# A change to a kernel

A Trainium2 kernel in raw Bass. Each change is traced through the code before it is run; then its result is given, and at the end why.

## The kernel

This version passes the check below. Parts that the changes do not touch are left out, as marked.

~~~python
import numpy as np
import concourse.bass as bass
from concourse import mybir
from contextlib import ExitStack
F32 = mybir.dt.float32
I32 = mybir.dt.int32
I16 = mybir.dt.int16
ALU = mybir.AluOpType
ACT = mybir.ActivationFunctionType
AX = mybir.AxisListType
N, E, D = 6250, 206250, 64
D_EDGE = 32
P = 128
NT = -(-N // P)
NPAD = P * NT
# ... lines 16 to 21 stand in the diff
NO_NODE = 16384
MAX_PASSES = N // W + 1
BIG = 1.0e30
LN_EPS = BN_EPS = 1e-5
ROW0 = D + 2
# ... lines 27 to 33 stand in the diff
    with ctx:
        def sb(name, shape, dt=F32):
            return ctx.enter_context(nc.sbuf_tensor(name, shape, dt))
        def ps(name, shape):
            return ctx.enter_context(nc.psum_tensor(name, shape, F32))
        def sem(name):
            return ctx.enter_context(nc.semaphore(name))
        def dram(name, shape, dt=F32):
            return nc.dram_tensor(name, shape, dt, kind="Internal").ap()
        h0_rows = dram("h0_rows", (NPAD, ROW0))
        h_rows = [dram(f"h_rows{i}", (NPAD, D)) for i in range(3)]
        win_rows = [dram(f"win_rows{i}", (NROWS, D)) for i in range(2)]
# ... lines 46 to 52 stand in the diff
        arena = sb("arena", [P, NT * ST0])
        state = arena[:, :].rearrange("p (t f) -> p t f", f=ST0)
        cat = arena[:, 0:NT * 2 * D].rearrange("p (t f) -> p t f", f=2 * D)
        y1t = arena[:, 0:NPAD]
        hT = sb("hT", [P, NPAD])
        ident = sb("ident", [P, P])
        ones = sb("ones", [P, P])
        col = sb("col", [P, 8, NT])
        w1_sb = sb("w1_sb", [D, 2 * D])
        w2_sb = sb("w2_sb", [2 * D, D])
        wsd_sb = sb("wsd_sb", [D + 1, 2 * D])
        wv_sb = sb("wv_sb", [2 * D, D])
        bv_sb = sb("bv_sb", [P, D])
        par = sb("par", [P, 8])
# ... lines 67 to 73 stand in the diff
        base = sb("base", [1, C], I32)
# ... lines 75 to 82 stand in the diff
        lhs = sb("lhs", [W + D_EDGE, 2, EC])
        off_window = sb("off_window", [W, 2, EC])
# ... lines 85 to 94 stand in the diff
        ps_a = ps("ps_a", [P, 512])
        ps_b = ps("ps_b", [P, 512])
        banks = [ps_t[:, 4 * i:4 * i + 4, :].rearrange("p a b -> p (a b)") for i in range(4)]
        def iota_rows():
            return iota_row[:, 1, :].rearrange("p (o w) -> p o w", o=1).to_broadcast([P, G, W])
        def per_edge(a):
            return a.rearrange("p (g o) -> p g o", o=1).to_broadcast([P, G, W])
        def per_node(a):
            return a.rearrange("p (t o) -> p t o", o=1).to_broadcast([P, NT, D])
        def node_rows(table, width):
            return table[0:NPAD, 0:width].rearrange("(p t) f -> p t f", t=NT)
        s_load = sem("s_load")
        s_vec = sem("s_vec")
        s_act = sem("s_act")
        s_pool = sem("s_pool")
# ... lines 110 to 116 stand in the diff
            counts[which.name] = counts.get(which.name, 0) + by
            return counts.get(which.name, 0)
        def at(which):
            return counts.get(which.name, 0)
        def link(eng, ins):
            eng.wait_ge(s_vec, bump(s_vec, ins))
        with nc.Block() as block:
            @block.sync
            def _(sp):
                def load(dst, src):
                    bump(s_load, sp.dma_start(dst, src), 16)
                load(x[:, :, :], x_in.rearrange("(p t) f -> p t f", t=NT))
                load(src_sb[:, :], src_c)
                load(arena[:, 0:T].bitcast(I32), dst_c)
                load(hT[0:C, 0:EC].bitcast(I32), dst_r)
                with nc.allow_non_contiguous_dma("a value per partition"):
                    load(par[:, 0:1], b1.rearrange("(p o) -> p o", o=1))
                    load(par[:, 1:2], gamma1.rearrange("(p o) -> p o", o=1))
                    load(par[:, 2:3], beta1.rearrange("(p o) -> p o", o=1))
                    load(par[0:D, 3:4], b2.rearrange("(p o) -> p o", o=1))
                    load(par[0:D, 4:5], gamma2.rearrange("(p o) -> p o", o=1))
                    load(par[0:D, 5:6], beta2.rearrange("(p o) -> p o", o=1))
                    load(par[:, 6:7], beta.rearrange("(p o) -> p o", o=1).to_broadcast([P, 1]))
                    load(par[:, 7:8], eps.rearrange("(p o) -> p o", o=1).to_broadcast([P, 1]))
# ... lines 141 to 143 left out
                load(wsd_sb[0:D, D:2 * D], w_e[D + D_EDGE:2 * D + D_EDGE, :])
                load(wsd_sb[D:D + 1, D:2 * D], b_e.rearrange("(o f) -> o f", o=1))
                for j in range(2):
                    load(win[W:W + D_EDGE, j, :], w_e[D:D + D_EDGE, :])
                load(wv_sb[:, :], w_v)
                load(bv_sb[:, :], b_v.rearrange("(o f) -> o f", o=1).to_broadcast([P, D]))
            @block.gpsimd
            def _(pool):
                pool.memset(ident[:, :], 0.0).then_inc(s_pool, 1)
                pool.wait_ge(s_pool, 1)
                pool.affine_select(out=ident[:, :], in_=ident[:, :], compare_op=ALU.not_equal, fill=1.0,
                                   base=0, pattern=[[-1, P]], channel_multiplier=1).then_inc(s_pool, 1)
                pool.iota(iota_row[:, 0, :], pattern=[[1, W]], base=0, channel_multiplier=0,
                          allow_small_or_imprecise_dtypes=True).then_inc(s_pool, 1)
                pool.iota(iota_col[:, 0:1], pattern=[[0, 1]], base=0, channel_multiplier=1,
                          allow_small_or_imprecise_dtypes=True).then_inc(s_pool, 1)
                pool.wait_ge(s_pool, 4)
            @block.vector
# ... lines 162 to 168 stand in the diff
            @block.vector
            def _(dve):
                dst, dstf, real = hT[0:C, 0:EC].bitcast(I32), hT[0:C, 2048:2048 + EC], hT[0:C, 4096:4096 + EC]
                link(dve, dve.tensor_copy(dstf, dst))
                link(dve, dve.tensor_reduce(stat[0:C, 0:1], dstf, AX.X, ALU.min))
                link(dve, dve.tensor_scalar(real, dstf, float(N), None, ALU.is_lt))
                link(dve, dve.tensor_tensor(real, dstf, real, ALU.mult))
                link(dve, dve.tensor_reduce(stat[0:C, 2:3], real, AX.X, ALU.max))
                link(dve, dve.tensor_tensor(stat[0:C, 1:2], stat[0:C, 2:3], stat[0:C, 0:1], ALU.subtract))
                counts["spans known"] = at(s_vec)
                link(dve, dve.tensor_scalar(rel16[0:C, :], dstf, stat[0:C, 0:1], None, ALU.subtract))
                counts["rows relative"] = at(s_vec)
                dve.wait_ge(s_spans, 16)
                link(dve, dve.tensor_copy(base0[0:1, :], spans[0:1, :, 0]))
                link(dve, dve.tensor_reduce(stat[0:1, 4:5], spans[0:1, :, 1], AX.X, ALU.max))
# ... lines 184 to 186 left out
                link(dve, dve.tensor_scalar(passes[0:1, 1:2], passes[0:1, 0:1], 1.0, None, ALU.add))
                link(dve, dve.tensor_copy(dcol[:, 0:T], arena[:, 0:T].bitcast(I32)))
                link(dve, dve.tensor_tensor(
                    dcol[:, 0:T].rearrange("p (c g) -> p c g", g=G),
                    dcol[:, 0:T].rearrange("p (c g) -> p c g", g=G),
                    spans[:, :, 0:1].to_broadcast([P, C, G]), ALU.subtract))
            @block.sync
            def _(sp):
                sp.wait_ge(s_vec, counts["spans known"])
                sp.dma_start(span_d, stat[0:C, 0:2]).then_inc(s_store, 16)
                sp.wait_ge(s_store, 16)
                sp.dma_start(spans[:, :, :], span_d.rearrange("(o c) f -> o c f", o=1)
# ... lines 199 to 207 stand in the diff
                link(dve, dve.memset(arena[:, :], 0.0))
                link(dve, dve.memset(state[:, :, S_MAX:S_MAX + 1], -BIG))
                counts["zeroed"] = at(s_vec)
            @block.sync
            def _(sp):
                sp.wait_ge(s_vec, counts["zeroed"])
                bump(s_store, sp.dma_start(node_rows(state0, ST0), state), 16)
                bump(s_store, sp.dma_start(state0[NPAD:NROWS, :], state[:, 0, :]), 16)
                for table in sums + win_rows:
                    bump(s_store, sp.dma_start(node_rows(table, D), tmp[:, :, :]), 16)
                    bump(s_store, sp.dma_start(table[NPAD:NROWS, :], tmp[:, 0, :]), 16)
                sp.wait_ge(s_store, at(s_store))
        def layernorm_relu():
            mean, var = col[:, 0, :], col[:, 1, :]
            with nc.Block() as block:
                @block.vector
                def _(dve):
                    link(dve, dve.tensor_reduce(mean, x[:, :, :], AX.X, ALU.add))
                    link(dve, dve.tensor_scalar(mean, mean, 1.0 / D, None, ALU.mult))
                    link(dve, dve.tensor_tensor(h[:, :, :], x[:, :, :], per_node(mean), ALU.subtract))
                    link(dve, dve.tensor_tensor(tmp[:, :, :], h[:, :, :], h[:, :, :], ALU.mult))
                    link(dve, dve.tensor_reduce(var, tmp[:, :, :], AX.X, ALU.add))
                    link(dve, dve.tensor_scalar(var, var, 1.0 / D, LN_EPS, ALU.mult, ALU.add))
                    counts["variance"] = at(s_vec)
# ... lines 232 to 236 left out
                def _(act):
                    act.wait_ge(s_vec, counts["variance"])
                    bump(s_act, act.activation(var, var, ACT.Sqrt))
        def transpose_nodes(rows, width, to):
            first, done = at(s_pe), at(s_vec)
            by_node = to.rearrange("f (p t) -> f t p", t=NT)
            starts = list(range(0, NT, 4))
            with nc.Block() as block:
                @block.tensor
                def _(pe):
                    for n, t0 in enumerate(starts):
                        if n >= 2:
                            pe.wait_ge(s_vec, done + n - 1)
                        for t in range(t0, min(t0 + 4, NT)):
                            last = pe.transpose(banks[n % 2][0:width, (t - t0) * P:(t - t0 + 1) * P],
# ... lines 252 to 262 left out
        def project(weights, rows_in, to, bias, gamma, shift, width, stats):
            pe0, act0 = at(s_pe), at(s_act)
            mv, scale = bna[0:width, 0:2], bna[0:width, 2:3]
# ... lines 266 to 290 left out
            with nc.Block() as block:
                @block.vector
                def _(dve):
                    dve.wait_ge(s_act, at(s_act) + 1)
                    link(dve, dve.reciprocal(scale, scale))
                    link(dve, dve.tensor_tensor(scale, scale, gamma, ALU.mult))
                    link(dve, dve.tensor_tensor(bna[0:width, 3:4], mv[:, 0:1], scale, ALU.mult))
                    link(dve, dve.tensor_tensor(bna[0:width, 4:5], shift, bna[0:width, 3:4], ALU.subtract))
                    counts["affine"] = at(s_vec)
                @block.scalar
                def _(act):
                    bump(s_act, act.activation(scale, scale, ACT.Sqrt))
                    act.wait_ge(s_vec, counts["affine"])
                    bump(s_act, act.activation(to, to, ACT.Relu, scale=scale, bias=bna[0:width, 4:5]))
                    act.wait_ge(s_act, at(s_act))
        def store_rows(pairs):
            with nc.Block() as block:
                @block.sync
                def _(sp):
                    for table, rows in pairs:
                        bump(s_store, sp.dma_start(table, rows), 16)
                    sp.wait_ge(s_store, at(s_store))
        def load_rows(rows, table):
            with nc.Block() as block:
                @block.sync
                def _(sp):
# ... lines 317 to 326 stand in the diff
        def start_counts(eng, *names):
            for name in names:
                eng.sem_inc(e[name], START[name])
        def start_windows():
            with nc.Block() as block:
                @block.vector
                def _(dve):
                    bump(s_vec, dve.tensor_copy(base[:, :], base0[:, :]))
                    bump(s_vec, dve.tensor_copy(iota_row[:, 1, :], iota_row[:, 0, :]))
                    link(dve, dve.tensor_copy(iota_col[:, 1:2], iota_col[:, 0:1]))
        def next_windows():
            with nc.Block() as block:
                @block.vector
                def _(dve):
                    dve.tensor_scalar(base[:, :], base[:, :], float(W), float(N), ALU.add, ALU.min)
                    dve.tensor_scalar(iota_row[:, 1, :], iota_row[:, 1, :], float(W), None, ALU.add)
                    dve.tensor_scalar(iota_col[:, 1:2], iota_col[:, 1:2], float(W), None, ALU.add)
        def over_windows(one_pass):
            start_windows()
            n = nc.values_load(passes[0:1, 1:2], min_val=1, max_val=MAX_PASSES)
# ... lines 347 to 364 stand in the diff
                    for t in range(G):
                        pool.indirect_dma_start(
# ... lines 367 to 524 stand in the diff
        def sum_pass(table, total):
            with nc.Block() as block:
                @block.gpsimd
                def _(pool):
                    gather_chunks(pool, table, D)
# ... lines 530 to 553 stand in the diff
                            dve.tensor_tensor(st_out[:, 0:D], st_in[:, 0:D], ps_a[0:W, 0:D],
# ... lines 555 to 563 stand in the diff
            act.dma_start(st_in[:, 0:D], rows).then_inc(e["state"], 16)
            act.wait_ge(e["merged"], done("merged", k))
            act.dma_start(rows, st_out[:, 0:D]).then_inc(e["stored"], 16)
            act.wait_ge(e["stored"], k * 16 + 16)
        def message_pass():
            with nc.Block() as block:
                @block.gpsimd
                def _(pool):
# ... lines 572 to 622 stand in the diff
                            dve.tensor_tensor(weighted[:, :, :], g[:, j, :, 0:D], ps_x[:, 0:G, :],
                                              ALU.add).then_inc(e["score"], 1)
                            dve.wait_ge(e["state"], k * 16 + 16)
                            dve.wait_ge(e["summed"], done("summed", k))
                            dve.tensor_tensor(st_out[:, 0:D], st_in[:, 0:D], ps_a[0:W, 0:D],
# ... lines 628 to 636 stand in the diff
                            act.activation(weighted[:, :, :], weighted[:, :, :], ACT.Relu
                                           ).then_inc(e["p"], 1)
                            act.wait_ge(e["merged"], done("merged", k))
                            act.dma_start(rows, st_out[:, 0:D]).then_inc(e["stored"], 16)
                            act.wait_ge(e["stored"], k * 16 + 16)
        layernorm_relu()
        norm, inv = col[:, 0, :], col[:, 1, :]
        with nc.Block() as block:
            @block.vector
            def _(dve):
                link(dve, dve.tensor_tensor(tmp[:, :, :], h[:, :, :], h[:, :, :], ALU.mult))
                link(dve, dve.tensor_reduce(norm, tmp[:, :, :], AX.X, ALU.add))
                counts["squares"] = at(s_vec)
                link(dve, dve.tensor_copy(state[:, :, 0:D], h[:, :, :]))
                link(dve, dve.memset(state[:, :, D:D + 1], 1.0))
# ... lines 652 to 654 left out
                link(dve, dve.tensor_copy(state[:, :, D + 1:D + 2], col[:, 1, :].rearrange("p (t o) -> p t o", o=1)))
                link(dve, dve.tensor_tensor(tmp[:, :, :], h[:, :, :], per_node(inv), ALU.mult))
            @block.scalar
            def _(act):
                act.wait_ge(s_vec, counts["squares"])
                bump(s_act, act.activation(norm, norm, ACT.Sqrt))
        store_rows([(node_rows(h0_rows, ROW0), state[:, :, 0:ROW0]), (node_rows(win_rows[0], D), tmp[:, :, :])])
# ... lines 662 to 688 left out
        with nc.Block() as block:
# ... lines 690 to 693 left out
            def _(pe):
                for n, t0 in enumerate(starts):
                    if n >= 2:
                        pe.wait_ge(s_vec, vec0 + n - 1)
                    for t in range(t0, min(t0 + 8, NT)):
                        last = pe.transpose(banks[n % 2][:, (t - t0) * D:(t - t0 + 1) * D], by_node[:, t, :],
# ... lines 700 to 712 left out
        with nc.Block() as block:
# ... lines 714 to 718 left out
            def _(pe):
                pe.wait_ge(s_vec, vec0 + 1)
                for n, t0 in enumerate(starts):
                    if n >= 2:
                        pe.wait_ge(s_vec, vec0 + n)
                    for t in range(t0, min(t0 + 4, NT)):
                        last = pe.matmul(banks[n % 2][:, (t - t0) * P:(t - t0 + 1) * P], hT_nodes[:, t, :],
# ... lines 726 to 745 left out
        with nc.Block() as block:
# ... lines 747 to 750 left out
            def _(pe):
                for n, t0 in enumerate(starts):
                    if n >= 2:
                        pe.wait_ge(s_vec, vec0 + n - 1)
                    for t in range(t0, min(t0 + 8, NT)):
                        last = pe.matmul(banks[n % 2][:, (t - t0) * D:(t - t0 + 1) * D], cat_nodes[:, t, :],
# ... lines 757 to 772 left out
        with nc.Block() as block:
# ... lines 774 to 778 left out
            def _(sp):
                sp.wait_ge(s_vec, counts["x"])
                bump(s_store, sp.dma_start(out.rearrange("(p t) f -> p t f", t=NT), x[:, :, :]), 16)
                sp.wait_ge(s_store, at(s_store))
# ... lines 783 to 793 left out
def lay_out(inputs):
# ... lines 795 to 798 left out
    dst = edges(a["dst"].astype(np.int32), NO_NODE)
# ... lines 800 to 812 left out
~~~

## The check

Each version is built for the chip and then run in the instruction-level simulator with its race detector on. The run must end, and the outputs must be finite and agree with the reference within bounds. A version can fail by a data race, a semaphore race, a deadlock, NaN or inf, wrong values, a read of memory that it has not written, or a refusal by the build. The simulator fills memory that was never written with NaN and refuses most reads of bytes that still belong to an earlier tile. The race detector takes semaphore waits and drains, with what follows from them, as order. Queue order serves between TensorE's matmuls and transposes, except in the row-tile case below; on another engine it does not order a compute instruction's write after an earlier compute instruction's read, whatever the distance. It also counts as data races, when nothing orders them, two engines on one PSUM bank and 32-partition quadrant, reads included; two matmuls from different row tiles of one tiling mode into one bank and quadrant; and two Pool instructions in which different Q7 cores both read or both write the same 16 partitions, the cores being counted from each operand's start partition. A wait on an engine's compute instruction covers its earlier compute instructions. Most reads of SBUF or PSUM bytes last written under another tensor's name are refused, padding included.

## Change 1, to the kernel above

~~~diff
--- before.py
+++ after.py
@@ -16,6 +16,8 @@
 NROWS = NPAD + P
 G = 14
 C = -(-E // (P * G))
+NS = 4
+GROUPS = C // NS
 T = C * G
 EC = G * P
 W = 64
@@ -27,7 +29,7 @@
 ST0 = 2 * D + 3
 S_DEN, S_MAX, S_EA, S_DEG = D, D + 1, D + 2, 2 * D + 2
 NQ = -(-NPAD // 512)
-assert C % 2 == 0 and N + W <= NROWS
+assert C % NS == 0 and NS % 2 == 0 and N + W <= NROWS
 def gnn_layers(nc, x_in, src_c, dst_c, dst_r, ea32_t, ea64_c, beta, eps, w1, b1, gamma1, beta1,
                w2, b2, gamma2, beta2, w_e, b_e, w_v, b_v, out):
     ctx = ExitStack()
@@ -46,7 +48,7 @@
         state0 = dram("state0", (NROWS, ST0))
         sums = [dram(f"sums{i}", (NROWS, D)) for i in range(3)]
         span_d = dram("span_d", (C, 2))
-        rel_rows = dram("rel_rows", (C + 1, EC), I16)
+        rel_rows = dram("rel_rows", (C, EC), I16)
         x = sb("x", [P, NT, D])
         h = sb("h", [P, NT, D])
         tmp = sb("tmp", [P, NT, D])
@@ -67,7 +69,7 @@
         bn1 = sb("bn1", [P, NQ, 6])
         bna = sb("bna", [P, 8])
         src_sb = sb("src_sb", [P, T], I32)
-        dcol = sb("dcol", [P, T + G])
+        dcol = sb("dcol", [P, T])
         iota_row = sb("iota_row", [P, 2, W])
         iota_col = sb("iota_col", [P, 2])
         base0 = sb("base0", [1, C], I32)
@@ -75,8 +77,8 @@
         spans = sb("spans", [P, C, 2])
         stat = sb("stat", [P, 8])
         passes = sb("passes", [1, 2], I32)
-        idx = sb("idx", [P, 2, G], I32)
-        g = sb("g", [P, 2, G, ROW0])
+        idx = sb("idx", [P, NS, G], I32)
+        g = sb("g", [P, NS, G, ROW0])
         onehot = sb("onehot", [P, 2, G, W])
         weighted = sb("weighted", [P, G, W])
         product = sb("product", [P, G, W])
@@ -85,10 +87,10 @@
         drow = sb("drow", [W, 2, EC], I16)
         ea = sb("ea", [P, 2, G, D + 1])
         win = sb("win", [W + D_EDGE, 2, D])
-        sc = sb("sc", [P, 4, G])
+        sc = sb("sc", [P, 2, 4, G])
         st_in = sb("st_in", [W, ST0])
         st_out = sb("st_out", [W, ST0])
-        mrg = sb("mrg", [W, 8])
+        mrg = sb("mrg", [W, 2, 8])
         rel16 = weighted[:, :, :].rearrange("p g w -> p (g w)").bitcast(I16)[:, 0:EC]
         ps_x = ps("ps_x", [P, 16, W])
         ps_t = ps("ps_t", [P, 16, P])
@@ -110,7 +112,6 @@
         s_pe = sem("s_pe")
         s_store = sem("s_store")
         s_spans = sem("s_spans")
-        d_step = sem("d_step")
         counts = {}
         def bump(which, ins, by=1):
             ins.then_inc(which, by)
@@ -162,7 +163,6 @@
             def _(dve):
                 dve.memset(ea[:, :, :, D:D + 1], 1.0)
                 dve.memset(wsd_sb[D:D + 1, 0:D], 0.0)
-                dve.memset(dcol[:, T:T + G], float(NO_NODE))
                 link(dve, dve.memset(tmp[:, :, :], 0.0))
                 dve.wait_ge(s_load, at(s_load))
         with nc.Block() as block:
@@ -199,9 +199,8 @@
                              .to_broadcast([P, C, 2])).then_inc(s_spans, 16)
                 sp.wait_ge(s_vec, counts["rows relative"])
                 sp.dma_start(rel_rows[0:C, :], rel16[0:C, :]).then_inc(s_store, 16)
-                sp.dma_start(rel_rows[C:C + 1, :], rel16[0:1, :]).then_inc(s_store, 16)
-                sp.wait_ge(s_store, 48)
-                counts[s_store.name] = 48
+                sp.wait_ge(s_store, 32)
+                counts[s_store.name] = 32
         with nc.Block() as block:
             @block.vector
             def _(dve):
@@ -317,10 +316,10 @@
                     bump(s_load, sp.dma_start(rows, table), 16)
                     sp.wait_ge(s_load, at(s_load))
         e = {name: sem("e_" + name) for name in (
-            "idx", "gathering", "reducing", "loading", "product", "columns", "rows0", "rows1", "rel0", "rel1", "attr0", "attr1", "win0", "win1", "hot", "dst",
+            "idx", "gathering", "reducing", "loading", "product", "columns", "dot", "new_top", "scaled", "spreading", "rows0", "rows1", "rows2", "rows3", "rel0", "rel1", "attr0", "attr1", "win0", "win1", "hot", "dst",
             "score", "spread", "top", "topped", "lowered", "p", "weighted", "summed", "attr_summed",
             "state", "pair", "scales", "merged", "stored")}
-        START = {"hot": 2, "dst": 2, "summed": 2, "attr_summed": 2,
+        START = {"hot": 2, "dst": 2, "summed": 4, "attr_summed": 2, "topped": 2,
                  "lowered": 1, "merged": 1, "top": 1, "score": 1, "product": 1}
         def done(name, k):
             return k + 1 + START.get(name, 0)
@@ -347,18 +346,16 @@
             with nc.Fori(0, n):
                 nc.gpsimd.dma_reset()
                 nc.all_engine_barrier()
-                for s in [*e.values(), d_step]:
+                for s in e.values():
                     nc.sync.sem_clear(s)
                 nc.all_engine_barrier()
                 one_pass()
                 next_windows()
-        def chunks(eng):
-            return eng.Fori(0, C // 2)
         def gather_chunks(pool, table, width):
-            with pool.Fori(0, C // 2) as i:
-                for j in range(2):
-                    k = i * 2 + j
-                    pool.wait_ge(e["summed"], done("summed", k - 2))
+            with pool.Fori(0, GROUPS) as i:
+                for j in range(NS):
+                    k = i * NS + j
+                    pool.wait_ge(e["summed"], done("summed", k - NS))
                     pool.tensor_copy(idx[:, j, :], src_sb[:, bass.ds(k * G, G)]).then_inc(e["idx"], 1)
                     pool.wait_ge(e["idx"], k + 1)
                     pool.sem_inc(e["gathering"], 1)
@@ -367,158 +364,177 @@
                             g[:, j, t, 0:width], None, table,
                             bass.IndirectOffsetOnAxis(ap=idx[:, j, t:t + 1], axis=0)
                         ).then_inc(e[f"rows{j}"], 16)
-            for j in range(2):
-                pool.wait_ge(e[f"rows{j}"], C // 2 * G * 16)
+            for j in range(NS):
+                pool.wait_ge(e[f"rows{j}"], GROUPS * G * 16)
         def window_of(eng, k):
             return eng.value_load(base[0:1, bass.ds(k, 1)], min_val=0, max_val=N)
         def attention_pass():
+            def loads(i, j):
+                return i * (NS * 8) + j // 2 * 16 + 16
+            def over_chunks(eng, step):
+                with eng.Fori(0, GROUPS - 1) as i:
+                    for j in range(NS):
+                        step(i, j, True)
+                for j in range(NS):
+                    step(GROUPS - 1, j, j < NS - 1)
             with nc.Block() as block:
                 @block.gpsimd
                 def _(pool):
                     gather_chunks(pool, h0_rows, ROW0)
                 @block.sync
                 def _(sp):
-                    def load_rel(k, j):
-                        sp.dma_start(drow[:, j, :], rel_rows[bass.ds(k, 1), :]
-                                     .to_broadcast([W, EC])).then_inc(e[f"rel{j}"], 16)
-                    with sp.Fori(0, C // 2) as i:
-                        for j in range(2):
-                            k = i * 2 + j
+                    with sp.Fori(0, GROUPS) as i:
+                        for j in range(NS):
+                            k, s = i * NS + j, j % 2
                             window = window_of(sp, k)
                             sp.wait_ge(e["hot"], done("hot", k - 2))
                             sp.sem_inc(e["loading"], 1)
-                            load_rel(k, j)
+                            sp.dma_start(drow[:, s, :], rel_rows[bass.ds(k, 1), :]
+                                         .to_broadcast([W, EC])).then_inc(e[f"rel{s}"], 16)
                             sp.wait_ge(e["dst"], done("dst", k - 2))
                             sp.sem_inc(e["loading"], 1)
-                            sp.dma_start(win[0:W, j, :], win_rows[0][bass.ds(window, W), :]
-                                         ).then_inc(e[f"win{j}"], 16)
+                            sp.dma_start(win[0:W, s, :], win_rows[0][bass.ds(window, W), :]
+                                         ).then_inc(e[f"win{s}"], 16)
                             sp.wait_ge(e["attr_summed"], done("attr_summed", k - 2))
                             sp.sem_inc(e["loading"], 1)
-                            sp.dma_start(ea[:, j, :, 0:D], ea64_c[bass.ds(k, 1), :, :, :]
-                                         .rearrange("o p g f -> (o p) g f")).then_inc(e[f"attr{j}"], 16)
-                    sp.wait_ge(e["hot"], done("hot", C - 2))
-                    load_rel(C, 0)
+                            sp.dma_start(ea[:, s, :, 0:D], ea64_c[bass.ds(k, 1), :, :, :]
+                                         .rearrange("o p g f -> (o p) g f")).then_inc(e[f"attr{s}"], 16)
                 @block.tensor
                 def _(pe):
-                    start_counts(pe, "dst", "summed", "attr_summed")
-                    def spread_rows(k, j, loaded):
+                    start_counts(pe, "dst", "summed", "attr_summed", "topped")
+                    def spread_rows(i, j):
+                        k, s = i * NS + j, j % 2
                         pe.wait_ge(e["hot"], done("hot", k))
-                        pe.wait_ge(e[f"win{j}"], loaded)
+                        pe.wait_ge(e[f"win{s}"], loads(i, j))
                         pe.wait_ge(e["product"], done("product", k - 1))
                         for t in range(G):
-                            last = pe.matmul(ps_x[:, t, :], lhs[0:W, j, t * P:(t + 1) * P],
-                                             win[0:W, j, :], start=True, stop=True)
+                            last = pe.matmul(ps_x[:, t, :], lhs[0:W, s, t * P:(t + 1) * P],
+                                             win[0:W, s, :], start=True, stop=True)
                         last.then_inc(e["dst"], 1)
-                    def rest(k, j, attributes, ahead):
+                    def spread_scores(i, j):
+                        k, s = i * NS + j, j % 2
+                        pe.wait_ge(e["top"], done("top", k - 1))
                         pe.wait_ge(e["score"], done("score", k))
-                        pe.wait_ge(e["top"], done("top", k - 1))
+                        pe.sem_inc(e["spreading"], 1)
                         for t in range(G):
-                            last = pe.transpose(ps_t[0:W, t, :], sc[:, 0, t:t + 1].to_broadcast([P, W]),
+                            last = pe.transpose(ps_t[0:W, t, :], sc[:, s, 0, t:t + 1].to_broadcast([P, W]),
                                                 ident[:, :])
                         last.then_inc(e["spread"], 1)
-                        if ahead is not None:
-                            spread_rows(k + 1, 1 - j, ahead)
+                    def step(i, j, more):
+                        k, s = i * NS + j, j % 2
+                        if more:
+                            spread_rows(i + (j + 1) // NS, (j + 1) % NS)
                         pe.wait_ge(e["top"], done("top", k))
                         for t in range(G):
-                            last = pe.matmul(ps_a[:, P + t:P + t + 1], lhs[0:W, j, t * P:(t + 1) * P],
-                                             mrg[:, 0:1], start=True, stop=True)
+                            last = pe.matmul(ps_a[:, P + t:P + t + 1], lhs[0:W, s, t * P:(t + 1) * P],
+                                             mrg[:, s, 0:1], start=True, stop=True)
                         last.then_inc(e["topped"], 1)
                         pe.wait_ge(e["columns"], k + 1)
-                        pe.wait_ge(e[f"attr{j}"], attributes)
+                        pe.wait_ge(e[f"attr{s}"], loads(i, j))
                         pe.wait_ge(e["merged"], done("merged", k - 1))
                         for t in range(G):
-                            last = pe.matmul(ps_b[0:W, 0:D + 1], onehot[:, j, t, :], ea[:, j, t, :],
+                            last = pe.matmul(ps_b[0:W, 0:D + 1], onehot[:, s, t, :], ea[:, s, t, :],
                                              start=(t == 0), stop=(t == G - 1))
                         last.then_inc(e["attr_summed"], 1)
+                        if more:
+                            spread_scores(i + (j + 1) // NS, (j + 1) % NS)
                         pe.wait_ge(e["weighted"], k + 1)
                         for t in range(G):
                             last = pe.matmul(ps_a[0:W, 0:D + 1], weighted[:, t, :], g[:, j, t, 0:D + 1],
                                              start=(t == 0), stop=(t == G - 1))
                         last.then_inc(e["summed"], 1)
-                    spread_rows(0, 0, 16)
-                    with pe.Fori(0, C // 2 - 1) as i:
-                        rest(i * 2, 0, i * 16 + 16, i * 16 + 16)
-                        rest(i * 2 + 1, 1, i * 16 + 16, i * 16 + 32)
-                    rest(C - 2, 0, C // 2 * 16, C // 2 * 16)
-                    rest(C - 1, 1, C // 2 * 16, None)
+                    spread_rows(0, 0)
+                    spread_scores(0, 0)
+                    over_chunks(pe, step)
                 @block.vector
                 def _(dve):
                     start_counts(dve, "hot", "lowered", "merged", "top", "score", "product")
-                    def one_hots(k, j, loaded):
-                        dve.wait_ge(e["summed"], done("summed", k - 2))
+                    def one_hots(i, j):
+                        k, s = i * NS + j, j % 2
+                        dve.wait_ge(e["topped"], done("topped", k - 2))
+                        dve.wait_ge(e[f"rel{s}"], loads(i, j))
+                        dve.tensor_scalar(lhs[0:W, s, :], drow[:, s, :], iota_col[0:W, 1:2], None,
+                                          ALU.is_equal)
+                        dve.tensor_scalar(off_window[:, s, :], drow[:, s, :], iota_col[0:W, 1:2], -BIG,
+                                          ALU.not_equal, ALU.mult).then_inc(e["hot"], 1)
+                    def scores(i, j):
+                        k, s = i * NS + j, j % 2
+                        dve.wait_ge(e[f"rows{j}"], i * (16 * G) + 16 * G)
+                        dve.wait_ge(e["dst"], done("dst", k))
+                        dve.tensor_tensor(product[:, :, :], g[:, j, :, 0:D], ps_x[:, 0:G, :],
+                                          ALU.mult).then_inc(e["product"], 1)
+                        dve.wait_ge(e["product"], done("product", k))
+                        dve.tensor_reduce(sc[:, s, 1, :], product[:, :, :], AX.X, ALU.add
+                                          ).then_inc(e["dot"], 1)
+                        dve.wait_ge(e["dot"], k + 1)
+                        dve.scalar_tensor_tensor(sc[:, s, 0, :], sc[:, s, 1, :], par[:, 6:7],
+                                                 g[:, j, :, D + 1], ALU.mult, ALU.mult
+                                                 ).then_inc(e["score"], 1)
+                    def maxima(i, j):
+                        k, s = i * NS + j, j % 2
+                        dve.wait_ge(e["spread"], k + 1)
+                        dve.sem_inc(e["reducing"], 1)
+                        dve.tensor_tensor_reduce(
+                            out=off_window[:, s, :].rearrange("w (g p) -> w g p", p=P),
+                            in0=ps_t[0:W, 0:G, :],
+                            in1=off_window[:, s, :].rearrange("w (g p) -> w g p", p=P),
+                            scale=1.0, scalar=-BIG, op0=ALU.add, op1=ALU.max,
+                            accum_out=mrg[:, s, 0:1]).then_inc(e["top"], 1)
+                    def step(i, j, more):
+                        k, s = i * NS + j, j % 2
+                        i1, j1 = i + (j + 1) // NS, (j + 1) % NS
                         dve.wait_ge(e["attr_summed"], done("attr_summed", k - 2))
-                        dve.wait_ge(e[f"rel{j}"], loaded)
-                        dve.tensor_scalar(lhs[0:W, j, :], drow[:, j, :], iota_col[0:W, 1:2], None,
-                                          ALU.is_equal)
-                        dve.tensor_scalar(off_window[:, j, :], drow[:, j, :], iota_col[0:W, 1:2], -BIG,
-                                          ALU.not_equal, ALU.mult).then_inc(e["hot"], 1)
-                    def columns(k, j):
-                        dve.tensor_tensor(onehot[:, j, :, :], per_edge(dcol[:, bass.ds(k * G, G)]),
+                        dve.tensor_tensor(onehot[:, s, :, :], per_edge(dcol[:, bass.ds(k * G, G)]),
                                           iota_rows(), ALU.is_equal).then_inc(e["columns"], 1)
-                    one_hots(0, 0, 16)
-                    columns(0, 0)
-                    with dve.Fori(0, C // 2) as i:
-                        for j in range(2):
-                            k = i * 2 + j
-                            dve.wait_ge(e[f"rows{j}"], i * (16 * G) + 16 * G)
-                            dve.wait_ge(e["dst"], done("dst", k))
-                            dve.tensor_tensor(product[:, :, :], g[:, j, :, 0:D], ps_x[:, 0:G, :],
-                                              ALU.mult).then_inc(e["product"], 1)
-                            dve.wait_ge(e["product"], done("product", k))
-                            dve.tensor_reduce(sc[:, 1, :], product[:, :, :], AX.X, ALU.add
-                                              ).then_inc(d_step, 1)
-                            dve.wait_ge(d_step, k * 3 + 1)
-                            dve.scalar_tensor_tensor(sc[:, 0, :], sc[:, 1, :], par[:, 6:7], g[:, j, :, D + 1],
-                                                     ALU.mult, ALU.mult).then_inc(e["score"], 1)
-                            one_hots(k + 1, 1 - j, i * 16 + 16 * (1 + j))
-                            dve.wait_ge(e["spread"], k + 1)
-                            dve.sem_inc(e["reducing"], 1)
-                            dve.tensor_tensor_reduce(
-                                out=off_window[:, j, :].rearrange("w (g p) -> w g p", p=P),
-                                in0=ps_t[0:W, 0:G, :],
-                                in1=off_window[:, j, :].rearrange("w (g p) -> w g p", p=P),
-                                scale=1.0, scalar=-BIG, op0=ALU.add, op1=ALU.max,
-                                accum_out=mrg[:, 0:1]).then_inc(e["top"], 1)
-                            dve.wait_ge(e["state"], k * 16 + 16)
-                            dve.wait_ge(e["top"], done("top", k))
-                            dve.tensor_tensor(mrg[:, 1:2], mrg[:, 0:1], st_in[:, S_MAX:S_MAX + 1],
-                                              ALU.max).then_inc(d_step, 1)
-                            dve.wait_ge(d_step, k * 3 + 2)
-                            dve.tensor_tensor(mrg[:, 2:3], st_in[:, S_MAX:S_MAX + 1], mrg[:, 1:2],
-                                              ALU.subtract)
-                            dve.tensor_tensor(mrg[:, 3:4], mrg[:, 0:1], mrg[:, 1:2],
-                                              ALU.subtract).then_inc(e["pair"], 1)
-                            columns(k + 1, 1 - j)
-                            dve.wait_ge(e["topped"], k + 1)
-                            dve.tensor_tensor(sc[:, 2, :], sc[:, 0, :], ps_a[:, P:P + G],
-                                              ALU.subtract).then_inc(e["lowered"], 1)
-                            dve.wait_ge(e["p"], k + 1)
-                            dve.tensor_tensor(weighted[:, :, :], onehot[:, j, :, :], per_edge(sc[:, 3, :]),
-                                              ALU.mult).then_inc(e["weighted"], 1)
-                            dve.wait_ge(e["scales"], k + 1)
-                            dve.tensor_scalar(st_out[:, 0:D + 1], st_in[:, 0:D + 1], mrg[:, 4:5], None,
-                                              ALU.mult).then_inc(d_step, 1)
-                            dve.tensor_copy(st_out[:, S_MAX:S_MAX + 1], mrg[:, 1:2])
-                            dve.wait_ge(e["attr_summed"], done("attr_summed", k))
-                            dve.tensor_tensor(st_out[:, S_EA:ST0], st_in[:, S_EA:ST0],
-                                              ps_b[0:W, 0:D + 1], ALU.add)
-                            dve.wait_ge(e["summed"], done("summed", k))
-                            dve.wait_ge(d_step, k * 3 + 3)
-                            dve.scalar_tensor_tensor(st_out[:, 0:D + 1], ps_a[0:W, 0:D + 1], mrg[:, 5:6],
-                                                     st_out[:, 0:D + 1], ALU.mult, ALU.add
-                                                     ).then_inc(e["merged"], 1)
+                        dve.wait_ge(e["state"], k * 16 + 16)
+                        dve.tensor_tensor(mrg[:, s, 1:2], mrg[:, s, 0:1], st_in[:, S_MAX:S_MAX + 1],
+                                          ALU.max).then_inc(e["new_top"], 1)
+                        dve.wait_ge(e["new_top"], k + 1)
+                        dve.tensor_tensor(mrg[:, s, 2:3], st_in[:, S_MAX:S_MAX + 1], mrg[:, s, 1:2],
+                                          ALU.subtract)
+                        dve.tensor_tensor(mrg[:, s, 3:4], mrg[:, s, 0:1], mrg[:, s, 1:2],
+                                          ALU.subtract).then_inc(e["pair"], 1)
+                        dve.wait_ge(e["topped"], done("topped", k))
+                        dve.tensor_tensor(sc[:, s, 2, :], sc[:, s, 0, :], ps_a[:, P:P + G],
+                                          ALU.subtract).then_inc(e["lowered"], 1)
+                        if more:
+                            scores(i1, j1)
+                        dve.wait_ge(e["summed"], done("summed", k - 1))
+                        dve.wait_ge(e["p"], k + 1)
+                        dve.tensor_tensor(weighted[:, :, :], onehot[:, s, :, :], per_edge(sc[:, s, 3, :]),
+                                          ALU.mult).then_inc(e["weighted"], 1)
+                        if more:
+                            maxima(i1, j1)
+                        if more and not (type(i) is int and j == NS - 2):
+                            one_hots(i + (j + 2) // NS, (j + 2) % NS)
+                        dve.wait_ge(e["scales"], k + 1)
+                        dve.tensor_scalar(st_out[:, 0:D + 1], st_in[:, 0:D + 1], mrg[:, s, 4:5], None,
+                                          ALU.mult).then_inc(e["scaled"], 1)
+                        dve.tensor_copy(st_out[:, S_MAX:S_MAX + 1], mrg[:, s, 1:2])
+                        dve.wait_ge(e["attr_summed"], done("attr_summed", k))
+                        dve.tensor_tensor(st_out[:, S_EA:ST0], st_in[:, S_EA:ST0],
+                                          ps_b[0:W, 0:D + 1], ALU.add)
+                        dve.wait_ge(e["summed"], done("summed", k))
+                        dve.wait_ge(e["scaled"], k + 1)
+                        dve.scalar_tensor_tensor(st_out[:, 0:D + 1], ps_a[0:W, 0:D + 1], mrg[:, s, 5:6],
+                                                 st_out[:, 0:D + 1], ALU.mult, ALU.add
+                                                 ).then_inc(e["merged"], 1)
+                    one_hots(0, 0)
+                    one_hots(0, 1)
+                    scores(0, 0)
+                    maxima(0, 0)
+                    over_chunks(dve, step)
                 @block.scalar
                 def _(act):
-                    with act.Fori(0, C // 2) as i:
-                        for j in range(2):
-                            k = i * 2 + j
-                            window = window_of(act, k)
-                            rows = state0[bass.ds(window, W), :]
+                    with act.Fori(0, GROUPS) as i:
+                        for j in range(NS):
+                            k, s = i * NS + j, j % 2
+                            rows = state0[bass.ds(window_of(act, k), W), :]
                             act.dma_start(st_in[:, :], rows).then_inc(e["state"], 16)
                             act.wait_ge(e["pair"], k + 1)
-                            act.activation(mrg[:, 4:6], mrg[:, 2:4], ACT.Exp).then_inc(e["scales"], 1)
+                            act.activation(mrg[:, s, 4:6], mrg[:, s, 2:4], ACT.Exp).then_inc(e["scales"], 1)
                             act.wait_ge(e["lowered"], done("lowered", k))
-                            act.activation(sc[:, 3, :], sc[:, 2, :], ACT.Exp).then_inc(e["p"], 1)
+                            act.activation(sc[:, s, 3, :], sc[:, s, 2, :], ACT.Exp).then_inc(e["p"], 1)
                             act.wait_ge(e["merged"], done("merged", k))
                             act.dma_start(rows, st_out[:, :]).then_inc(e["stored"], 16)
                             act.wait_ge(e["stored"], k * 16 + 16)
@@ -530,24 +546,24 @@
                 @block.tensor
                 def _(pe):
                     start_counts(pe, "summed")
-                    with pe.Fori(0, C // 2) as i:
-                        for j in range(2):
-                            k = i * 2 + j
+                    with pe.Fori(0, GROUPS) as i:
+                        for j in range(NS):
+                            k = i * NS + j
                             pe.wait_ge(e["hot"], done("hot", k))
                             pe.wait_ge(e[f"rows{j}"], i * (16 * G) + 16 * G)
                             pe.wait_ge(e["merged"], done("merged", k - 1))
                             for t in range(G):
-                                last = pe.matmul(ps_a[0:W, 0:D], onehot[:, j, t, :], g[:, j, t, 0:D],
+                                last = pe.matmul(ps_a[0:W, 0:D], onehot[:, j % 2, t, :], g[:, j, t, 0:D],
                                                  start=(t == 0), stop=(t == G - 1))
                             last.then_inc(e["summed"], 1)
                 @block.vector
                 def _(dve):
                     start_counts(dve, "hot", "merged")
-                    with dve.Fori(0, C // 2) as i:
-                        for j in range(2):
-                            k = i * 2 + j
+                    with dve.Fori(0, GROUPS) as i:
+                        for j in range(NS):
+                            k = i * NS + j
                             dve.wait_ge(e["summed"], done("summed", k - 1))
-                            dve.tensor_tensor(onehot[:, j, :, :], per_edge(dcol[:, bass.ds(k * G, G)]),
+                            dve.tensor_tensor(onehot[:, j % 2, :, :], per_edge(dcol[:, bass.ds(k * G, G)]),
                                               iota_rows(), ALU.is_equal).then_inc(e["hot"], 1)
                             dve.wait_ge(e["state"], k * 16 + 16)
                             dve.wait_ge(e["summed"], done("summed", k))
@@ -555,9 +571,9 @@
                                               ALU.add).then_inc(e["merged"], 1)
                 @block.scalar
                 def _(act):
-                    with act.Fori(0, C // 2) as i:
-                        for j in range(2):
-                            k = i * 2 + j
+                    with act.Fori(0, GROUPS) as i:
+                        for j in range(NS):
+                            k = i * NS + j
                             add_window(act, total, k)
         def add_window(act, total, k):
             rows = total[bass.ds(window_of(act, k), W), :]
@@ -572,51 +588,51 @@
                     gather_chunks(pool, h_rows[1], D)
                 @block.sync
                 def _(sp):
-                    with sp.Fori(0, C // 2) as i:
-                        for j in range(2):
-                            k = i * 2 + j
+                    with sp.Fori(0, GROUPS) as i:
+                        for j in range(NS):
+                            k = i * NS + j
                             window = window_of(sp, k)
                             sp.wait_ge(e["hot"], done("hot", k - 2))
                             sp.sem_inc(e["loading"], 1)
-                            sp.dma_start(drow[:, j, :], rel_rows[bass.ds(k, 1), :]
-                                         .to_broadcast([W, EC])).then_inc(e[f"rel{j}"], 16)
+                            sp.dma_start(drow[:, j % 2, :], rel_rows[bass.ds(k, 1), :]
+                                         .to_broadcast([W, EC])).then_inc(e[f"rel{j % 2}"], 16)
                             sp.wait_ge(e["dst"], done("dst", k - 2))
                             sp.sem_inc(e["loading"], 1)
-                            sp.dma_start(lhs[W:W + D_EDGE, j, :], ea32_t[:, bass.ds(k * EC, EC)]
-                                         ).then_inc(e[f"attr{j}"], 16)
-                            sp.dma_start(win[0:W, j, :], win_rows[1][bass.ds(window, W), :]
-                                         ).then_inc(e[f"win{j}"], 16)
+                            sp.dma_start(lhs[W:W + D_EDGE, j % 2, :], ea32_t[:, bass.ds(k * EC, EC)]
+                                         ).then_inc(e[f"attr{j % 2}"], 16)
+                            sp.dma_start(win[0:W, j % 2, :], win_rows[1][bass.ds(window, W), :]
+                                         ).then_inc(e[f"win{j % 2}"], 16)
                 @block.tensor
                 def _(pe):
                     start_counts(pe, "dst", "summed")
-                    with pe.Fori(0, C // 2) as i:
-                        for j in range(2):
-                            k = i * 2 + j
+                    with pe.Fori(0, GROUPS) as i:
+                        for j in range(NS):
+                            k = i * NS + j
                             pe.wait_ge(e["hot"], done("hot", k))
-                            pe.wait_ge(e[f"attr{j}"], i * 16 + 16)
-                            pe.wait_ge(e[f"win{j}"], i * 16 + 16)
+                            pe.wait_ge(e[f"attr{j % 2}"], i * (NS * 8) + j // 2 * 16 + 16)
+                            pe.wait_ge(e[f"win{j % 2}"], i * (NS * 8) + j // 2 * 16 + 16)
                             pe.wait_ge(e["score"], done("score", k - 1))
                             for t in range(G):
-                                last = pe.matmul(ps_x[:, t, :], lhs[:, j, t * P:(t + 1) * P],
-                                                 win[:, j, :], start=True, stop=True)
+                                last = pe.matmul(ps_x[:, t, :], lhs[:, j % 2, t * P:(t + 1) * P],
+                                                 win[:, j % 2, :], start=True, stop=True)
                             last.then_inc(e["dst"], 1)
                             pe.wait_ge(e["p"], k + 1)
                             pe.wait_ge(e["merged"], done("merged", k - 1))
                             for t in range(G):
-                                last = pe.matmul(ps_a[0:W, 0:D], onehot[:, j, t, :], weighted[:, t, :],
+                                last = pe.matmul(ps_a[0:W, 0:D], onehot[:, j % 2, t, :], weighted[:, t, :],
                                                  start=(t == 0), stop=(t == G - 1))
                             last.then_inc(e["summed"], 1)
                 @block.vector
                 def _(dve):
                     start_counts(dve, "hot", "merged", "score")
-                    with dve.Fori(0, C // 2) as i:
-                        for j in range(2):
-                            k = i * 2 + j
+                    with dve.Fori(0, GROUPS) as i:
+                        for j in range(NS):
+                            k = i * NS + j
                             dve.wait_ge(e["summed"], done("summed", k - 1))
-                            dve.tensor_tensor(onehot[:, j, :, :], per_edge(dcol[:, bass.ds(k * G, G)]),
+                            dve.tensor_tensor(onehot[:, j % 2, :, :], per_edge(dcol[:, bass.ds(k * G, G)]),
                                               iota_rows(), ALU.is_equal)
-                            dve.wait_ge(e[f"rel{j}"], i * 16 + 16)
-                            dve.tensor_scalar(lhs[0:W, j, :], drow[:, j, :], iota_col[0:W, 1:2], None,
+                            dve.wait_ge(e[f"rel{j % 2}"], i * (NS * 8) + j // 2 * 16 + 16)
+                            dve.tensor_scalar(lhs[0:W, j % 2, :], drow[:, j % 2, :], iota_col[0:W, 1:2], None,
                                               ALU.is_equal).then_inc(e["hot"], 1)
                             dve.wait_ge(e[f"rows{j}"], i * (16 * G) + 16 * G)
                             dve.wait_ge(e["dst"], done("dst", k))
@@ -628,9 +644,9 @@
                                               ALU.add).then_inc(e["merged"], 1)
                 @block.scalar
                 def _(act):
-                    with act.Fori(0, C // 2) as i:
-                        for j in range(2):
-                            k = i * 2 + j
+                    with act.Fori(0, GROUPS) as i:
+                        for j in range(NS):
+                            k = i * NS + j
                             rows = sums[1][bass.ds(window_of(act, k), W), :]
                             act.dma_start(st_in[:, 0:D], rows).then_inc(e["state"], 16)
                             act.wait_ge(e["score"], done("score", k))
~~~

### Trace

1. Hunks in order.
- Constants: `NS = 4`, `GROUPS = C // NS`, and a new assert.
- `rel_rows` loses its spare row; `dcol` loses G columns, with the memset and DMA that filled them.
- `idx` and `g` get 4 slots. `sc` and `mrg` get 2 slots.
- `d_step` goes; `dot`, `new_top`, `scaled`, `spreading`, `rows2`, `rows3` arrive. `START` has "summed" 4 and "topped" 2.
- `gather_chunks` runs four deep.
- The attention pass is re-pipelined on TensorE (ps_x, ps_t, ps_a, ps_b), VectorE and ScalarE.
- The sum and message passes run `GROUPS` by `NS`, with `j % 2` for two-slot buffers.

2. Shapes. P*G = 1792 and 206250/1792 = 115.09, so C = 116 and GROUPS = 29. The assert holds: 116 % 4 = 0. The largest k is 28*4+3 = 115, so `rel_rows` with 116 rows and `dcol` with 116*14 columns cover every access. The old reads of row C came from `load_rel(C, 0)` and the lookahead, both removed.

The store count before the zeroing block falls from 48 to 32, matching two DMAs of 16. `g` grows by 2*14*66*4 = 7392 bytes a partition.

3. Is the gather ring correct? It waits `done("summed", k - NS)` = k-3+4 = k+1. With a start of 4, k = 0..3 pass and k = 4 needs 5, which is chunk 0 summed. Slot j is then free. Each `rows{j}` sees 16*14 = 224 per group, and readers wait `i * (16 * G) + 16 * G`. The final wait is 29*224, which agrees.

4. Do the two-slot load counts agree? `loads(i, j)` = 32i + 16*(j//2) + 16. Slot 0 is loaded at j = 0 and 2: 16 and 32 in group 0, 48 at i = 1. Each next load into a slot waits for consumers of k-2, so two loads on one semaphore do not overlap. The sum and message passes use the same formula and also start "summed" at 4; `done("summed", -1)` = 4 passes at k = 0.

5. Does the attention pass deadlock? VectorE prologue: `one_hots(0,0)` waits topped >= 1 and `one_hots(0,1)` waits topped >= 2, against a start of 2. TensorE `spread_rows(0,0)` waits hot >= 3, given by the first one_hots. Scores set score 2, `spread_scores` sets spread 1, maxima set top 2.

In step k TensorE needs top(k), columns(k), then score(k+1); VectorE gives score(k+1) after topped(k). Spread(k+1) precedes TensorE's wait on weighted(k), so VectorE's maxima(k+1) can proceed. At i = 27, j = 2, `one_hots` takes (28,0). In the static tail j = 2 skips it and j = 3 has `more` False. No cycle appears.

6. VectorE reuse. `one_hots(k+2)` rewrites `lhs` and `off_window` after topped(k), which follows top(k). `onehot[s]` at k is rewritten after attr_summed(k-2), and the weighted(k-2) read is covered because step k-1 waited summed(k-2). `weighted` is rewritten after summed(k-1). `sc[s,0]` at k+1 was last read by chunk k-1, covered by the p wait of step k-1. These close.

7. The old code had `dve.wait_ge(e["top"], done("top", k))` before reading `mrg[:, 0:1]`; it is gone. Is the read ordered now? For k >= 1, state(k) is loaded by ScalarE's queue after merged(k-1), and maxima(k) precedes merged(k-1) on VectorE, so the state wait covers it.

For k = 0 the state DMA waits for nothing from VectorE: the waits between `maxima(0, 0)` and `dve.tensor_tensor(mrg[:, s, 1:2], mrg[:, s, 0:1], ...)` are attr_summed >= 1, met by the start count, and state >= 16. No semaphore orders this read after write. The Trainium skill's VectorE page says the drain does not make a same-engine read-after-write safe, though it measured one intervening op as removing the stale read, and the onehot op intervenes. This is a suspicion of an unordered pair at k = 0.

8. PSUM bank of `ps_a`. It is [P, 512] fp32: 2 KiB, one bank. It holds the weighted sums at 0:D+1 and the per-edge maxima at P:P+G. Writers: topped(k) on partitions 0-127, summed(k) on partitions 0-63. VectorE readers: lowered(k) on 0-127, and merged(k), which reads `ps_a[0:W, 0:D + 1]` on 0-63.

Is lowered(k) apart from summed(k)? TensorE waits weighted(k), issued after lowered(k) on VectorE and covering it. Ordered.

Is merged(k) apart from topped(k+1)? After summed(k), TensorE enters step k+1:
- `spread_rows(k+2)` waits hot(k+2), win, and product(k+1);
- `pe.wait_ge(e["top"], done("top", k))`, here top(k+1);
- then 14 matmuls into `ps_a[:, P + t:P + t + 1]`.

Where does VectorE post those? In step k the order is scores(k+1) giving product(k+1), weighted(k), `maxima(i1, j1)` giving top(k+1), `one_hots` giving hot(k+2), and only then scales, the st_out writes, the summed(k) wait and merged(k). All of TensorE's gates are therefore met before merged(k).

The wait that would cover it, `pe.wait_ge(e["merged"], done("merged", k - 1))`, stands after the topped matmuls, ahead of ps_b.

9. With k = 0: TensorE finishes summed(0) at 5, writes ps_x for chunk 2 once hot(2) has come, sees top >= 3 from maxima of chunk 1, and writes ps_a columns 128-141. VectorE, released by summed >= 5, reads ps_a columns 0-64 on partitions 0-63. Same bank, quadrants 0 and 1, different engines, no order either way. In the old loop the maxima of chunk k+1 came after merged(k), so top(k+1) covered that read; the hoist lost it. Different columns do not help: the PSUM page of the Trainium skill says a different address in the same bank and quadrant still collides.

10. Remaining banks. ps_b: attr_summed(k+1) follows merged(k). ps_t: transposes(k+1) wait top(k). ps_x: spread_rows(k+1) waits product(k). All ordered. The message pass keeps its waits.

11. Weighing. The ps_a conflict recurs at every chunk but the last and nothing orders it; the k = 0 `mrg` read comes earlier but rests on how same-engine reads are judged. Both are the same kind of failure. The forecast is a data race, with TensorE writing ps_a against VectorE's merge read.

Verdict before the run: it fails with a data race (chance of passing: 5 in 100).

### Result

The version failed with a data race.

~~~text
RaceCondition: Single-core race (core 0)
READ(mrg) without proper synchronization with prior op WRITE(mrg) which is DVE instruction #47, but this READ is only synchronized with DVE instructions through #46.
Prior Instruction I-1504 : DVE TENSOR_TENSOR_REDUCE_ADD_MAX out=[dt.float32@off_window_set:[[3584, 64], [1, 1792]], dt.float32@mrg_set:[[16, 64], [1, 1]]] in=[dt.float32@ps_t_set:[[2048, 64], [1, 1792]], dt.float32@off_window_set:[[3584, 64], [1, 1792]], -1000000000000000000000000000000, 1] isa_opcode=174 verify=True op_name=TENSOR_TENSOR_REDUCE_ADD_MAX rd1_en=True subdim=0 shape=CustomDveShape.TTSS imm2=0.0 row=1 perf_max=0 stateful=False 
Current Instruction I-1527 : DVE TensorTensor wait:S[e_state]>=R[DVE_tmp_1524] out=[dt.float32@mrg_set+1:[[16, 64], [1, 1]]] in=[dt.float32@mrg_set:[[16, 64], [1, 1]], dt.float32@st_in_set+65:[[131, 64], [1, 1]]] op=AluOpType.max  update:S[e_new_top]++1
~~~

## Trying a fix

Step 7 found this: READ(mrg), I-1527, waits only on e_state and sees DVE through #46, while the prior WRITE(mrg), I-1504 from `maxima(0, 0)`, is #47. The `top` wait must return. Steps 8 and 9 name the ps_a conflict, which needs merged(k-1) before the topped matmuls.

~~~diff
--- before.py
+++ after.py
@@ -426,4 +426,5 @@
                             spread_rows(i + (j + 1) // NS, (j + 1) % NS)
                         pe.wait_ge(e["top"], done("top", k))
+                        pe.wait_ge(e["merged"], done("merged", k - 1))
                         for t in range(G):
                             last = pe.matmul(ps_a[:, P + t:P + t + 1], lhs[0:W, s, t * P:(t + 1) * P],
@@ -488,4 +489,5 @@
                                           iota_rows(), ALU.is_equal).then_inc(e["columns"], 1)
                         dve.wait_ge(e["state"], k * 16 + 16)
+                        dve.wait_ge(e["top"], done("top", k))
                         dve.tensor_tensor(mrg[:, s, 1:2], mrg[:, s, 0:1], st_in[:, S_MAX:S_MAX + 1],
                                           ALU.max).then_inc(e["new_top"], 1)
~~~

Top reaches k+2 with maxima(k), before step k, so the VectorE wait orders the mrg read. At k = 0 the merged wait is met by its start of 1. Later, merged(k-1) needs only dst(k), spread(k), topped(k-1), attr_summed(k-1) and summed(k-1), all issued in or before TensorE's step k-1, so no cycle forms. The early maxima and one-hots stay. No space or count changes; the risk is another hidden race in the reordered pass. Chance of passing: 87 in 100.

The patched version passed the check.

The run confirms that the two waits together pass the check; neither hunk was run alone, so the ps_a one is not proven, and the patched version was not run on a chip. By the printed code the patch orders both pairs. It gives up the overlap of the topped matmuls with the previous merge, and leaves a redundant merged wait before ps_b. The forecast's "needs only" is false: merged(k-1) also needs rows, rel, state, scales and p.

## Why change 1 failed

The deciding rule is the stated check: waits and drains, with what follows from them, order accesses, and between compute instructions queue order serves only TensorE's matmuls and transposes, the row-tile case apart. Before the change, the top wait stood directly ahead of the `mrg` read at every chunk.

For ps_a the rule is that two engines on one PSUM bank and quadrant must be ordered, reads included. Before the change, the maxima of the next chunk came after the merge, so the top count covered it.

For the reported pair only the checker is likely to object, since the `onehot` op intervenes. This pair on a chip was not run.

The trace in hindsight. The forecast was right about a data race, but by a different leading cause: step 11 put "TensorE writing ps_a against VectorE's merge read" first, and the message names the mrg pair.

Step 7 had found that pair, at chunk 0, with the right missing wait. Step 11's "rests on how same-engine reads are judged" is true, but the stated check already settles it: with no wait or drain that covers the write, it counts no VectorE queue order between the two, so the pair fails.

Step 4's "The sum and message passes use the same formula" is false for the sum pass, whose printed waits on loaded data are the rows counts and the state count `k * 16 + 16`.

Step 8's "All of TensorE's gates are therefore met before merged(k)" goes too far for the win gate: a DMA from the sync engine raises it, and it may come before or after merged(k). No wait ties the two, so the second fault of steps 8 and 9 stands. The patched version lacks it, since a merged wait now also precedes the topped matmuls. That conflict alone was not run; on a chip such a collision does harm.

To carry over. When a loop is re-pipelined and a producer moves into a prologue, check at the first trip too that each read of its result, also one on the producer's own engine unless that is TensorE, still has a wait or an explicit drain covering the write, since later trips may be covered by a wait that the first trip meets too early.
